# Moving the late-group and overflow bookkeeping of the adjacency build from VectorE to GpSimd and ScalarE, with a 16-bit window-offset table

A Trainium2 kernel in raw Bass, reviewed for correctness before it was run.

## The reference

~~~python
import numpy as np
import jax
import jax.numpy as jnp
def _softmax(x, axis=-1):
    return jax.nn.softmax(x, axis=axis)
def _gelu(x):
    return jax.nn.gelu(x, approximate=True)
def _silu(x):
    return jax.nn.silu(x)
def _sigmoid(x):
    return jax.nn.sigmoid(x)
def _layernorm(x, axis=-1, eps=1e-05):
    m = jnp.mean(x, axis=axis, keepdims=True)
    v = jnp.var(x, axis=axis, keepdims=True)
    return (x - m) / jnp.sqrt(v + eps)
def _scatter_add(tgt, idx, src, axis=0):
    return tgt.at[idx].add(src)
def _segment_sum(src, seg, n):
    return jax.ops.segment_sum(src, seg, n)
kernel_name = 'mk_gnn_preln_d2_gnn_r8_b4a96e'
def setup_inputs(seed: int=0):
    np.random.seed(seed)
    _w = jnp.asarray
    def _rec_inputs():
        import jax
        import jax.numpy as jnp
        _gk = jax.random.key(seed)
        x = -7.329e-05 + 0.9999 * jax.random.normal(jax.random.fold_in(_gk, 1), (1250, 1024), jnp.float32)
        src = jax.random.randint(jax.random.fold_in(_gk, 2), (40000,), 0, 1250, jnp.int32)
        dst = jnp.minimum((1250 * jax.random.uniform(jax.random.fold_in(_gk, 3), (40000,)) ** 2.0).astype(jnp.int32), 9999)
        _o = jnp.argsort(dst, stable=True)
        src = src[_o]
        dst = dst[_o]
        edge_weight = -0.000130211 + 0.031236 * jax.random.normal(jax.random.fold_in(_gk, 13), (40000,), jnp.float32)
        return (x, src, dst, edge_weight)
    x, src, dst, edge_weight = _rec_inputs()
    def _L0_gnn_setup():
        import jax, jax.numpy as jnp
        import numpy as np
        INDIM = 1024
        OUTDIM = 1024
        NNZ = 8192
        N = 6250
        key = jax.random.key(seed)
        k1, k2, k3, k4, k5 = jax.random.split(key, 5)
        x = jax.random.normal(k1, (N, INDIM), dtype=jnp.float32)
        stdv = np.sqrt(6.0 / (INDIM + OUTDIM))
        nnz_weight = jax.random.uniform(k2, (NNZ,), dtype=jnp.float32, minval=-stdv, maxval=stdv)
        bias = jax.random.normal(k3, (OUTDIM,), dtype=jnp.float32) * 0.02
        row = jax.random.randint(k4, (NNZ,), 0, OUTDIM, dtype=jnp.int64)
        col = jax.random.randint(k5, (NNZ,), 0, INDIM, dtype=jnp.int64)
        edge_index = jnp.stack([row, col])
        return {'x': x, 'nnz_weight': nnz_weight, 'bias': bias, 'edge_index': edge_index}
    _L0_gnn_all = _L0_gnn_setup()
    _L0_gnn_in = {k: v for k, v in _L0_gnn_all.items() if k in ('bias',)}
    del _L0_gnn_all
    def _L1_gnn_setup():
        import jax, jax.numpy as jnp
        import numpy as np
        N_NODES = 3125
        N_EDGES = 50000
        D = 1024
        def _sage_layer(h, edge_src, edge_dst, deg_inv, W_self, W_neigh, b):
            msg = h[edge_src]
            agg = jax.ops.segment_sum(msg, edge_dst, num_segments=h.shape[0])
            mean = agg * deg_inv[:, None]
            return h @ W_self + mean @ W_neigh + b
        key = jax.random.key(seed)
        ks = jax.random.split(key, 8)
        s = 1.0 / np.sqrt(D)
        return {'x': jax.random.normal(ks[0], (N_NODES, D), dtype=jnp.float32), 'edge_src': jax.random.randint(ks[1], (N_EDGES,), 0, N_NODES, dtype=jnp.int32), 'edge_dst': jax.random.randint(ks[2], (N_EDGES,), 0, N_NODES, dtype=jnp.int32), 'W_self0': jax.random.normal(ks[3], (D, D), dtype=jnp.float32) * s, 'W_neigh0': jax.random.normal(ks[4], (D, D), dtype=jnp.float32) * s, 'b0': jnp.zeros((D,), dtype=jnp.float32), 'W_self1': jax.random.normal(ks[5], (D, D), dtype=jnp.float32) * s, 'W_neigh1': jax.random.normal(ks[6], (D, D), dtype=jnp.float32) * s, 'b1': jnp.zeros((D,), dtype=jnp.float32)}
    _L1_gnn_all = _L1_gnn_setup()
    _L1_gnn_in = {k: v for k, v in _L1_gnn_all.items() if k in ('W_self0', 'W_neigh0', 'b0', 'W_self1', 'W_neigh1', 'b1')}
    del _L1_gnn_all
    return {'x': x, 'src': src, 'dst': dst, 'edge_weight': edge_weight, 'L0_gnn_bias': _L0_gnn_in['bias'], 'L1_gnn_W_self0': _L1_gnn_in['W_self0'], 'L1_gnn_W_neigh0': _L1_gnn_in['W_neigh0'], 'L1_gnn_b0': _L1_gnn_in['b0'], 'L1_gnn_W_self1': _L1_gnn_in['W_self1'], 'L1_gnn_W_neigh1': _L1_gnn_in['W_neigh1'], 'L1_gnn_b1': _L1_gnn_in['b1']}
def reference(x, src, dst, edge_weight, L0_gnn_bias, L1_gnn_W_self0, L1_gnn_W_neigh0, L1_gnn_b0, L1_gnn_W_self1, L1_gnn_W_neigh1, L1_gnn_b1):
    import jax
    import jax.numpy as jnp
    def _L0_gnn_ref(x, nnz_weight, bias, edge_index):
        import jax, jax.numpy as jnp
        import numpy as np
        INDIM = 1024
        OUTDIM = 1024
        NNZ = 8192
        N = 6250
        row, col = (edge_index[0], edge_index[1])
        W = jnp.zeros((OUTDIM, INDIM), dtype=nnz_weight.dtype).at[row, col].add(nnz_weight)
        return x @ W.T + bias
    def _L1_gnn_ref(x, edge_src, edge_dst, W_self0, W_neigh0, b0, W_self1, W_neigh1, b1):
        import jax, jax.numpy as jnp
        import numpy as np
        N_NODES = 3125
        N_EDGES = 50000
        D = 1024
        def _sage_layer(h, edge_src, edge_dst, deg_inv, W_self, W_neigh, b):
            msg = h[edge_src]
            agg = jax.ops.segment_sum(msg, edge_dst, num_segments=h.shape[0])
            mean = agg * deg_inv[:, None]
            return h @ W_self + mean @ W_neigh + b
        N = x.shape[0]
        deg = jax.ops.segment_sum(jnp.ones_like(edge_dst, dtype=x.dtype), edge_dst, num_segments=N)
        deg_inv = 1.0 / jnp.maximum(deg, 1.0)
        h = jax.nn.relu(_sage_layer(x, edge_src, edge_dst, deg_inv, W_self0, W_neigh0, b0))
        out = _sage_layer(h, edge_src, edge_dst, deg_inv, W_self1, W_neigh1, b1)
        return out
    edge_index = jnp.stack([src, dst])
    h = jnp.maximum(_layernorm(x, axis=-1), 0.0)
    x = x + _L0_gnn_ref(h, edge_weight, L0_gnn_bias, edge_index)
    h = jnp.maximum(_layernorm(x, axis=-1), 0.0)
    x = x + _L1_gnn_ref(h, src, dst, L1_gnn_W_self0, L1_gnn_W_neigh0, L1_gnn_b0, L1_gnn_W_self1, L1_gnn_W_neigh1, L1_gnn_b1)
    return x
_drawn_inputs = setup_inputs
def setup_inputs(seed=0):
    import zlib
    import numpy as np
    out = dict(_drawn_inputs(seed))
    spreads = {'L1_gnn_b0': (0.0, 0.1), 'L1_gnn_b1': (0.0, 0.1)}
    factors = {'L0_gnn_bias': 2.896}
    for name, (base, spread) in spreads.items():
        noise = np.random.default_rng([zlib.crc32(name.encode()), seed]).standard_normal(out[name].shape)
        drawn = base * np.exp(spread * noise) if base else spread * noise
        out[name] = jnp.asarray(drawn.astype(out[name].dtype))
    for name, factor in factors.items():
        out[name] = (out[name] * factor).astype(out[name].dtype)
    return out
~~~

## The kernel before

This version passed the check below.

Parts that the change does not touch are left out, as marked.

~~~python
from contextlib import ExitStack
import concourse.bass as bass
from concourse import mybir
F32 = mybir.dt.float32
F32R = mybir.dt.float32r
BF16 = mybir.dt.bfloat16
U16 = mybir.dt.uint16
I16 = mybir.dt.int16
I32 = mybir.dt.int32
ALU = mybir.AluOpType
ACT = mybir.ActivationFunctionType
AX_X = mybir.AxisListType.X
P = 128
N = 1250
F = 1024
E = 40000
NT = 128
TN = -(-N // NT)
NL = N - NT * (TN - 1)
KT = F // P
HF = F // 2
HK = KT // 2
EP = 125
GC = 8
NG = E // (EP * GC)
WD = 10
AW = 50
WW = 64
TW = F // NT
KA = WD * TN
KW = WD * TW
LS = KA + 3 * KW
WDS = [4] * 12 + [6] * 8 + [8] * 7 + [WD] * 13
SHARED = [8, 8, 4, 2, 2, 2] + [1] * 34
SHARES = (8, 4, 2)
TIERS = sorted(set(WDS))[1:]
LATE = 37
LG = NG - LATE
EARLY_STARTS = [(j, c) for j in range(LATE) for c in range(0, GC, SHARED[j])]
STARTS = EARLY_STARTS + [(j, c) for j in range(LATE, NG) for c in range(GC)]
NWIN = len(STARTS)
NP = N + AW
NW = F + WW
NK = -(-N // WD) + 1
TC = 4 * NT
NR = 6
NQ = 6
NV = 4
OFFW, BASEW, COLS = 0, 8, 12
LOADS = 16
NZ = 4
FIRST = 8
BASES = {0: range(4, 12), 1: range(12, 20), 2: range(20, 28), 3: range(28, LATE)}
TURN_STATS = 8
OV = WD
WAITED_FOR = 5
NCONST = 13
NLATER = 3 * len(set(WDS)) + 1
SETS = [(0, 8), (8, 11), (11, 13), (13, 15), (15, 17)] + [(j, j + 1) for j in range(17, LATE)]
SET_OF = {j: w for w, (a, b) in enumerate(SETS) for j in range(a, b)}
TURN_ADDS = 40
MIX_ADDS = 21
LAST_ADDS = 2 * MIX_ADDS // 3
LATE_AT = 2
COUNTED_AT = [7, 8, 9, 19, 20, 21, 22, 23, 24, 25]
SUMMED_UP = {v + 2: k for k, v in enumerate(COUNTED_AT)}
AT_TOP = 29
MEAN_AT = 5
EPS = 1e-5
EXACT = 4096
MAGIC = 1.5 * 2.0 ** 23
NX = 4
ROWS_AT = 10
H0_AT = (14, 16)
H0_HI_AT = 19
LAST_UNITS = 2
OLD_AT = 6
EARLY = NG // 2
EARLY_STEPS = 5
NS = 4
STEPS = 7
PAIRS = TN // 2
VL = STEPS * PAIRS
VT = 2 * VL
OL = 2 * TN
WB = 2 * HK
LEFT = [[(0, 0)], [(0, 1)], [(1, 0), (1, 1)], [(0, 0)], [(1, 1)], [(0, 0), (1, 0)], [(0, 1)]]
RIGHT = [(0, 0), (1, 0), (0, 0), (1, 1), (1, 0), (0, 1), (1, 1)]
RIGHT_FIRST = {2: (0, 1), 5: (1, 1)}
LEFT_SUMS = (2, 3, 5, 6)
RIGHT_SUMS = (2, 3, 4, 5)
BLOCKS_AT = [(0, 2), (2, 4), (4, 6), (6, 8), (8, 8)]
NR_A = 3
HALF_A = PAIRS * NT // 2
NS_G = 4
NO = 4
NX1 = NO + 2
LAST = HF // 2
WIDENED = {0: (0, 0), 1: (0, 1), 4: (1, 1)}
SUMMED = (2, 3, 6)
OUT_OF_P = {1: (0, 0), 6: (1, 0), 5: (1, 1), 4: (0, 1)}
RIGHT_A = {0: "B11", 1: "B21", 2: "T1", 3: "T2", 4: "T4", 5: "T3", 6: "B22"}
BANKS_A = {0: 0, 1: 0, 3: 1, 2: 2, 6: 2, 5: 3, 4: 3}
# ... lines 104 to 108 left out
A_SEQ = by_pairs(0, 1) + [(3, i) for i in range(PAIRS)] + by_pairs(2, 6) + by_pairs(5, 4)
AT_STEP = {step: u for u, step in enumerate(A_SEQ)}
OUTS = [(u, OUT_OF_P[p][0], i + PAIRS * OUT_OF_P[p][1]) for u, (p, i) in enumerate(A_SEQ) if p in OUT_OF_P]
OUT_STEP = [u for u, half, n in OUTS]
OUT_AT = {u: o for o, u in enumerate(OUT_STEP)}
NTH_OUT = {(half, n): o for o, (u, half, n) in enumerate(OUTS)}
FREED_BY = {PAIRS * BANKS_A[p] + i: OUT_AT[u] for u, (p, i) in enumerate(A_SEQ) if p in (1, 6, 4)}
HIGHS = [("B11", k) for k in range(PAIRS)] + [("B21", k) for k in range(3)]
# ... lines 117 to 119 left out
LOWS = [("B11", k) for k in range(PAIRS)] + [("T1", 0), ("T1", 1)] + [("T2", k) for k in range(PAIRS)]
LOWS += [("T1", k) for k in range(2, PAIRS)] + [(what, k) for what in ("B22", "T3", "T4") for k in range(PAIRS)]
SUMS_G = [(what, k) for k in range(PAIRS) for what in ("T1", "T2")] + [("T4", k) for k in range(3)]
SUMS_G += [("T4", 3), ("T3", 0), ("T4", 4), ("T3", 1)] + [("T3", k) for k in range(2, PAIRS)]
GROUP_ENDS = [2 * PAIRS, 3 * PAIRS, 5 * PAIRS]
# ... lines 125 to 132 left out
UNITS = units_of_windows()
NS_A = len(UNITS)
UNITS += [[(j, c) for c in range(b, b + GC // 2)] for j in range(LATE, NG) for b in (0, GC // 2)]
UNIT_OF = {start: (n, pos) for n, unit in enumerate(UNITS) for pos, start in enumerate(unit)}
NTH = {start: w for w, start in enumerate(STARTS)}
IN_MIXING = TURN_ADDS + MIX_ADDS * TN
FIRST_ADD = [0] + [TURN_ADDS + MIX_ADDS * i for i in range(TN)]
FIRST_ADD += [IN_MIXING + (len(EARLY_STARTS) - IN_MIXING) * v // (LATE_AT + 1) for v in range(LATE_AT + 2)]
FIRST_ADD += [len(EARLY_STARTS) + GC * u for u in range(1, LG)] + [NWIN - GC // 2, NWIN]
def build_program(nc, x, x_cols, dst, src_cols, dst_cols, weight_cols, L0_gnn_bias, L1_gnn_W_self0, L1_gnn_W_neigh0,
# ... lines 143 to 145 left out
    x1b_d = nc.dram_tensor("x1b_scratch", (TN, NT, F), F32, kind="Internal").ap()
    asum_d = nc.dram_tensor("asum_scratch", (NS_A, P, AW * TN), U16, kind="Internal").ap()
    prod_d = [[nc.dram_tensor(f"prod{layer}{which}_scratch", (2, TN, NT, HF), F32, kind="Internal").ap()
               for which in "gs"] for layer in range(2)]
    hT_d = [nc.dram_tensor(f"hT{layer}_scratch", (TN, P, KT, NT), F32, kind="Internal").ap() for layer in range(2)]
    with ctx:
        def sb(name, shape, dt, scope=ctx):
            return scope.enter_context(nc.sbuf_tensor(name, shape, dt))
        def sem(name):
            return ctx.enter_context(nc.semaphore(name))
        bank = [ctx.enter_context(nc.psum_tensor(f"bank{i}", [P, 512], F32)) for i in range(8)]
        AT = sb("AT", [P, NP * TN], U16)
# ... lines 158 to 170 left out
        rstd = sb("rstd", [NT, 2, TN], F32)
        tab_a = sb("tab_a", [1, NG * GC], I32)
        iota = sb("iota", [EP, P], BF16)
        key2_late = sb("key2_late", [EP, LG, GC, 2], BF16)
        slo2_late = sb("slo2_late", [EP, LG, GC, 2], BF16)
        build = ExitStack()
        asum = sb("asum", [P, NV, AW * TN], U16, build)
        tab = sb("tab", [1, NG, GC], I32, build)
        tab_w = sb("tab_w", [1, NG], I32, build)
        tab_o = sb("tab_o", [1, NG * GC], I32, build)
        more = sb("more", [1, NG, 2], I32, build)
        mores = sb("mores", [1, 1], I32, build)
        dst_g = sb("dst_g", [NG, GC, EP], I32, build)
        src_c = sb("src_c", [EP, NG, GC], I32, build)
        dst_c = sb("dst_c", [EP, NG, GC], I32, build)
        w_c = sb("w_c", [EP, NG, GC], F32, build)
        low = sb("low", [NG, GC], F32, build)
        first = sb("first", [NG, GC], F32, build)
        shared = sb("shared", [NG, len(SHARES), GC], F32, build)
        alone = sb("alone", [NG, len(SHARES)], F32, build)
        narrow = sb("narrow", [NG, 1], F32, build)
        base_w = sb("base_w", [NG, 1], F32, build)
        base_d = sb("base_d", [NG, NG], F32, build)
        base_2 = sb("base_2", [NG, 2], F32, build)
        base_r = sb("base_r", [NG, 2, NG], F32, build)
        not_in = sb("not_in", [NG, 2, NG], F32, build)
        tier_of = sb("tier_of", [EP, NG], F32, build)
        limit = sb("limit", [NG, 1], F32, build)
        shift = sb("shift", [NG, GC], F32, build)
        tab_g = sb("tab_g", [NG, COLS], I32, build)
        tens = sb("tens", [NG, EP], F32R, build)
        firsts_d = sb("firsts_d", [NG, NG, GC], F32R, build)
        furthest = sb("furthest", [EP, NG], F32, build)
        tab_s = sb("tab_s", [NG, GC], I32, build)
        general = sb("general", [NG, 1], F32, build)
        general_d = sb("general_d", [NG, LG], F32, build)
        tab_ag = sb("tab_ag", [NG, GC], I32, build)
        widest = sb("widest", [NG, 1], F32, build)
        further = sb("further", [NG, 1], F32, build)
        before = sb("before", [NG, NG], F32, build)
# ... lines 211 to 223 left out
        R = sb("R", [EP, NR, GC, P], BF16, build)
        L = sb("L", [EP, NQ, GC, LS], BF16, build)
# ... lines 226 to 242 left out
        T = sb("T", [P, WB, HF], F32, products)
        S = sb("S", [P, PAIRS, HF], F32, products)
# ... lines 245 to 280 left out
        WT = [v.rearrange("p (b n) -> p b n", b=KT) for v in (WThi, WTlo[:, :])]
# ... lines 282 to 297 left out
        def wait_low(eng, layer, what, k):
            if what == "B21":
                eng.wait_ge(s_low_b21, PAIRS * layer + k + 1)
            else:
                eng.wait_ge(s_low_g, len(LOWS) * layer + LOWS.index((what, k)) + 1)
        def sum_made(layer, what, k):
            return len(SUMS_G) * layer + SUMS_G.index((what, k)) + 1
# ... lines 305 to 658 left out
        def _(sp):
# ... lines 660 to 702 left out
            def load_b11(layer, k):
# ... lines 704 to 708 left out
                if k >= 2:
                    wait_low(sp, layer, "B11", k - 2)
                sp.dma_start(base[:, k % 2, :], prod_d[layer][0][0, k]).then_inc(s_gl[k % 2], 16)
            def load_staged(layer, what, k):
                at = staged_at(what, k)
# ... lines 714 to 752 left out
                    sp.dma_start(x1_tile(o), x1b_d[n][:, HF * half:HF * (half + 1)]).then_inc(s_sl[o % NO], 16)
            def load_bias(layer):
                if layer == 0:
                    sp.wait_ge(s_x1, TN)
                else:
                    sp.wait_ge(s_ag, AT_STEP[(5, PAIRS - 1)] + 1)
                sp.dma_start(b0[0:NT, :], (L1_gnn_b1 if layer else L1_gnn_b0).rearrange("(a d) -> a d", a=1)
                             .to_broadcast([NT, F])).then_inc(s_b0, 16)
            sp.wait_ge(s_tab, 1)
            sp.dma_start(tab_o[:, :], tab_g[:, OFFW:OFFW + GC]).then_inc(s_tabo, 16)
            sp.wait_ge(s_tabg, 2)
            sp.dma_start(tab_w[:, :], tab_g[:, BASEW:BASEW + 1]).then_inc(s_tabw, 16)
            sp.dma_start(tab_a[:, :], tab_ag[:, :]).then_inc(s_tabd, 16)
            for i in range(NX - 1):
                load_x(sp, i)
            sp.wait_ge(s_start, 1)
            sp.dma_start(tab[:, :, :], tab_s[:, :]).then_inc(s_tabs, 16)
            for n in range(NS_A):
                sp.wait_ge(s_asum, n + 1)
# ... lines 772 to 783 left out
            load_x(sp, NX - 1)
            sp.dma_start(bias[:, :], L0_gnn_bias.rearrange("(a d) -> a d", a=1).to_broadcast([NT, F])).then_inc(s_vec, 16)
            for c in range(NS):
                load_block(c)
# ... lines 788 to 844 left out
        def _(pool):
            pool.memset(alone[:, :], 0.0).then_inc(s_alone, 1)
            pool.memset(narrow[:, :], float(WD - WDS[0])).then_inc(s_alone, 1)
            pool.memset(ident[:, :], 0.0).then_inc(s_const, 1)
            pool.memset(tens[:, :].bitcast(F32), float(TN)).then_inc(s_const, 1)
            pool.memset(ones[:, :], 1.0).then_inc(s_const, 1)
            pool.memset(one[:, :], 1.0).then_inc(s_const, 1)
            pool.memset(not_in[:, :, :], 0.0).then_inc(s_const, 1)
            pool.wait_ge(s_alone, 2)
            for n, share in enumerate(SHARES):
                pool.affine_select(out=alone[:, n:n + 1], in_=alone[:, n:n + 1], compare_op=ALU.is_gt,
                                   fill=float(4 * N), base=sum(s >= share for s in SHARED), pattern=[[0, 1]],
                                   channel_multiplier=-1).then_inc(s_alone, 1)
            pool.wait_ge(s_const, 5)
            pool.affine_select(out=ident[:, :], in_=ident[:, :], compare_op=ALU.not_equal, fill=1.0, base=0,
                               pattern=[[-1, P]], channel_multiplier=1).then_inc(s_const, 1)
            for n, at_least in enumerate((ALU.is_ge, ALU.is_gt)):
                pool.affine_select(out=not_in[:, n, :], in_=not_in[:, n, :], compare_op=at_least, fill=float(4 * N),
                                   base=0, pattern=[[1, NG]], channel_multiplier=-1).then_inc(s_const, 1)
            pool.wait_ge(s_const, 8)
            for a, b in SETS:
                if b > a + 1:
                    pool.affine_select(out=not_in[:, 0, a:b], in_=not_in[:, 0, a:b], compare_op=ALU.is_ge, fill=0.0,
                                       base=-b, pattern=[[0, b - a]], channel_multiplier=1).then_inc(s_sets, 1)
                    pool.affine_select(out=not_in[:, 1, a:b], in_=not_in[:, 1, a:b], compare_op=ALU.is_gt,
                                       fill=float(4 * N), base=a, pattern=[[0, b - a]], channel_multiplier=-1) \
# ... lines 871 to 875 left out
            def places_of(wd, s, e, at):
                return pool.iota(places[wd][:, at:at + wd * (e - s)].rearrange("p (d s) -> p d s", s=e - s),
                                 [[TN, wd], [1, e - s]], base=s, channel_multiplier=0,
                                 allow_small_or_imprecise_dtypes=True)
            places_of(WDS[0], 0, TW, 0).then_inc(s_const, 1)
            places_of(WDS[0], TW, TN, TW * WDS[0]).then_inc(s_const, 1)
            for tier, wd in enumerate(TIERS):
                pool.wait_ge(s_alone, 2 + len(SHARES) + tier)
                pool.affine_select(out=narrow[:, :], in_=narrow[:, :], compare_op=ALU.is_gt,
                                   fill=float(WD - wd), base=sum(w < wd for w in WDS), pattern=[[0, 1]],
                                   channel_multiplier=-1).then_inc(s_alone, 1)
            pool.wait_ge(s_made, 1)
            pool.memset(before[:, :], 0.0).then_inc(s_later, 1)
            pool.iota(skip[:, :], [[KA, NK]], base=0, channel_multiplier=0,
                      allow_small_or_imprecise_dtypes=True).then_inc(s_later, 1)
            for wd in TIERS:
                places_of(wd, 0, TW, 0).then_inc(s_later, 1)
                places_of(wd, TW, TN, TW * wd).then_inc(s_later, 1)
            for wd in sorted(set(WDS)):
                a = WDS.index(wd)
                pool.memset(tier_of[:, a:a + WDS.count(wd)], float(TN * (WD - wd))).then_inc(s_later, 1)
            pool.wait_ge(s_later, 1)
            pool.affine_select(out=before[:, :], in_=before[:, :], compare_op=ALU.is_ge, fill=1.0, base=0,
                               pattern=[[-1, NG]], channel_multiplier=1).then_inc(s_later, 1)
            a_bases = []
            def add_asums(slot, first=0, last=None):
                for j, c in adds_in(slot)[first:last]:
                    n, pos = UNIT_OF[(j, c)]
# ... lines 904 to 1024 left out
        def _(act):
# ... lines 1026 to 1043 left out
            def columns_and_mean(i):
# ... lines 1045 to 1048 left out
                act.wait_ge(s_less, i - 1)
                act.activation(mean[:, i % 2, :], ident[:, :], ACT.Copy, scale=less[:, 0, i:i + 1]).then_inc(s_mean, 1)
            def normalize_x1(i):
                act.wait_ge(s_norm, i + 1)
# ... lines 1053 to 1070 left out
            act.wait_ge(s_edge[3], 16)
            act.copy(w2[:, :, :, 0, :], twice(w_c[:, :, :], NG)).then_inc(s_wc, 1)
            act.wait_ge(s_key, 1)
            act.copy(slo2[:, :, :, :], twice(slo[:, :, :], NG)).then_inc(s_twice, 1)
            act.wait_ge(s_low, 2)
            act.copy(tab_g[:, BASEW:COLS], base_w[:, :].to_broadcast([NG, COLS - BASEW])).then_inc(s_tabg, 1)
            act.activation(tab_ag[:, :], first[:, :], ACT.Copy, scale=float(TN // 2)).then_inc(s_tabg, 1)
            act.wait_ge(s_wp, 1)
            act.copy(w2[:, :, :, 1, :], twice(rest[:, :, :], NG)).then_inc(s_wc, 1)
            act.wait_ge(s_key, 2)
            act.copy(key2[:, 0:FIRST, :, :], twice(key[:, 0:FIRST, :], FIRST)).then_inc(s_twice, 1)
            act.wait_ge(s_wp, 2)
            act.copy(w2[:, 0:FIRST, :, 2, :], twice(rest[:, 0:FIRST, :], FIRST)).then_inc(s_wc, 1)
            act.copy(w2[:, FIRST:NG, :, 2, :], twice(rest[:, FIRST:NG, :], NG - FIRST)).then_inc(s_wc, 1)
            act.copy(key2[:, FIRST:NG, :, :], twice(key[:, FIRST:NG, :], NG - FIRST)).then_inc(s_twice, 1)
            act.copy(slo2_late[:, :, :, :], twice(slo[:, LATE:NG, :], LG)).then_inc(s_slate, 1)
            act.memzero(Wnat[:, :]).then_inc(s_zw, 1)
            act.memzero(zeros[:, quarter:4 * quarter]).then_inc(s_zat, 1)
            act.wait_ge(s_const, NCONST)
            act.wait_ge(s_tabw, 16)
            for j in range(LATE):
# ... lines 1092 to 1103 left out
                    act.wait_ge(s_unit, n + 1)
                    if n >= NV:
                        act.wait_ge(s_ad[n % NV], used(n - NV, NV))
                    for to, sums in zip(in_order(asum[:, n % NV, 0:unit_cols(n)]),
                                        parted(a_bank(n)[:, 0:unit_cols(n)], WDS[j])):
                        last = act.copy(to, sums)
                    last.then_inc(s_asum, 1)
                if j % LOADS == 0:
                    bases = load(act, tab_w[0:1, j:min(j + LOADS, LATE)], 0, F)
                if j + 1 < SETS[SET_OF[j]][1]:
                    continue
                act.wait_ge(s_wadd, SET_OF[j] + 1)
                for tiles in halves_of_tiles if j == LATE - 1 else [slice(0, TW)]:
                    act.copy(W3[:, tiles, bass.ds(bases[j % LOADS], WW)], by_tile(w_bank(j))[:, tiles, :]).then_inc(s_w, 1)
            for j in range(2 * KT):
                if j == TURN_STATS + 2:
                    columns_and_mean(2)
                    root_of(0, 2)
                act.wait_ge(s_wt, j + 1)
                act.copy(wt_part(WT[0], j), turn_bank(j)[:, 0:TC]).then_inc(s_wthi, 1)
            h0_hi(1)
            for n in range(NS_A - NV, NS_A):
# ... lines 1126 to 1135 left out
            def block_hi(c):
# ... lines 1137 to 1145 left out
                elif b == 0 and t >= 1:
                    act.wait_ge(s_mm, TN + PAIRS * (t - 1))
                act.copy(slot[t % 2][:, 0, HF * b:HF * (b + 1)], block_source(c)).then_inc(s_whi, 1)
            def operand_hi(v):
                layer, p, i = parts(v)
# ... lines 1151 to 1154 left out
                act.wait_ge(s_mm, TN + v - 2 if v >= 3 else TN - 1)
                act.copy(split_tile(v, 0), source(v)).then_inc(s_ohi, 1)
            for what, i in mix_order()[EARLY_STEPS:]:
                if what == "A":
# ... lines 1159 to 1183 left out
            def widen(layer, u):
# ... lines 1185 to 1192 left out
                elif p == 5:
                    wait_sum(act, 0, AT_STEP[(3, i)])
                act.copy(Ax[:, u % NR_A, :], left_of(p, i)).then_inc(s_ax, 1)
            def right_hi(layer, what, k):
                if what == "B11":
# ... lines 1198 to 1321 left out
        def _(pe):
# ... lines 1323 to 1339 left out
            def sums_of_W(j):
                q, r = j % NQ, j % NR
                for c in range(GC):
# ... lines 1343 to 1345 left out
                    for part in range(3):
                        last = pe.matmul(w_bank(j)[:, bass.ds(offsets[c - c % SHARED[j]], kw(j))], row,
                                         L[:, q, c, ka(j) + kw(j) * part:ka(j) + kw(j) * (part + 1)],
                                         start=False, stop=j == LATE - 1 and c == GC - 1 and part == 2)
                last.then_inc(s_wadd if j == LATE - 1 else s_used, 1)
            def old_W(w):
                j = SETS[w][1] - 1
# ... lines 1353 to 1366 left out
                return last
            def spread_mean(i):
                pe.wait_ge(s_mean, i - 1)
                if i >= 4:
                    pe.wait_ge(s_sub, i - 3)
                pe.matmul(mean_bank(i), all_ones[:, :], mean[:, i % 2, :], start=True, stop=True).then_inc(s_t0, 1)
            def further_rows():
                pe.wait_ge(s_later, NLATER)
                pe.wait_ge(s_spread, 1)
                row = bank[7][0:1, :]
                pe.matmul(row[:, 0:NG], further[:, :], ident[0:NG, 0:NG], start=True, stop=True)
                pe.matmul(row[:, NG:2 * NG], further[:, :], before[:, :], start=True, stop=True)
                pe.matmul(general_sums(), ones[:, 0:EP], general_d[:, :], start=True, stop=True)
                pe.matmul(row[:, 2 * NG:2 * NG + 1], further[:, :], ones[:, 0:1], start=True, stop=True) \
                    .then_inc(s_row, 1)
            def turn_h0_half(b):
                pe.wait_ge(s_h0, 1)
                for k in range(KT // 2 * b, KT // 2 * (b + 1)):
                    last = pe.transpose(bank[6 + b][:, NT * (k % 4):NT * (k % 4 + 1)], xh[:, 0, P * k:P * (k + 1)],
                                        ident[0:NT, 0:NT])
                if b == 1:
                    last.then_inc(s_t0, 1)
            offsets, base_of = [], {}
            def load_places(j):
                at = GC * j
                offsets[:] = load(pe, tab_o[0:1, at:at + 1 if SHARED[j] == GC else at + GC], 0, (WW - WD) * TW)
                if j in BASES:
                    base_of.update(zip(BASES[j], load(pe, tab_w[0:1, BASES[j].start:BASES[j].stop], 0, F)))
            for j in range(LATE):
                w = SET_OF[j]
                if j == 3:
                    pe.wait_ge(s_far, 1)
                    pe.transpose(furthest_turned(), furthest[:, :], ident[0:EP, 0:EP]).then_inc(s_fart, 1)
                if j == 0:
                    zero_W(0)
                    pe.wait_ge(s_tabo, 16)
                    pe.wait_ge(s_tabw, 16)
                if j <= WAITED_FOR:
                    load_places(j)
                pe.wait_ge(s_made, 2 * j + 2)
# ... lines 1407 to 1440 left out
            MIX_PARTS = ((0, 0), (1, 0), (0, 1))
# ... lines 1442 to 1449 left out
            def first_mix_step(k):
                pe.wait_ge(s_wthi, 2 * k + 2)
                pe.wait_ge(s_wtlo, 2 * k + 2)
                return mix_step(0, k)
            pe.wait_ge(s_w, len(SETS))
            pe.wait_ge(s_asum, NS_A)
            turn_weights(0)
            pe.wait_ge(s_w, len(SETS) + 1)
            for k in range(KT):
                if k > 0:
# ... lines 1460 to 1607 left out
        def _(dve):
            chained = [0]
            def tick(ins):
                chained[0] += 1
                ins.then_inc(s_dve, 1)
                return chained[0]
            def link(ins):
                dve.wait_ge(s_dve, tick(ins))
            dve.wait_ge(s_edge[0], 16)
            link(dve.tensor_reduce(low[:, :], dst_g[:, :, :], AX_X, ALU.min))
# ... lines 1618 to 1623 left out
            tile_done = tick(dve.tensor_scalar(tile_of[:, :, :], src_c[:, :, :], NT.bit_length() - 1, None,
                                               ALU.logical_shift_right))
            dve.wait_ge(s_dve, low_done)
            dve.wait_ge(s_const, 8)
            dve.tensor_tensor(base_d[:, :], ident[0:NG, 0:NG], base_w[:, :].to_broadcast([NG, NG]), ALU.mult) \
                .then_inc(s_bases, 1)
            dve.wait_ge(s_alone, 2 + len(SHARES))
            def least_of(n, share):
                each = [NG, GC // share, share]
# ... lines 1633 to 1636 left out
            least = tick(least_of(0, SHARES[0]))
            dve.wait_ge(s_dve, least)
            least = tick(least_of(1, SHARES[1]))
            dve.wait_ge(s_based, 1)
            dve.wait_ge(s_sets, 2 * sum(b > a + 1 for a, b in SETS))
            based = tick(dve.tensor_tensor(base_r[:, :, :], bank[7][0:NG, 0:NG].unsqueeze(1).to_broadcast([NG, 2, NG]),
                                           not_in[:, :, :], ALU.add))
            dve.wait_ge(s_dve, least)
            least = tick(least_of(2, SHARES[2]))
            dve.wait_ge(s_dve, based)
            based = tick(dve.tensor_reduce(base_2[:, :], base_r[:, :, :], AX_X, ALU.min))
            dve.wait_ge(s_dve, tile_done)
            dve.scalar_tensor_tensor(out=slo[:, :, :], in0=tile_of[:, :, :], scalar=-float(NT), in1=src_c[:, :, :],
                                     op0=ALU.mult, op1=ALU.add).then_inc(s_key, 1)
            dve.wait_ge(s_dve, based)
            link(dve.tensor_scalar(limit[:, :], base_2[:, 0:1], float(F), float(2 * N), ALU.is_ge, ALU.mult))
            link(dve.scalar_tensor_tensor(out=limit[:, :], in0=base_2[:, 0:1], scalar=float(WW - WD), in1=limit[:, :],
                                          op0=ALU.add, op1=ALU.add))
            dve.tensor_scalar(base_w[:, :], base_2[:, 0:1], float(F), None, ALU.min).then_inc(s_low, 1)
            dve.wait_ge(s_dve, least)
            dve.tensor_scalar(first[:, :], first[:, :], limit[:, 0:1], base_2[:, 1:2], ALU.min, ALU.min).then_inc(s_low, 1)
            dve.wait_ge(s_low, 2)
            shifted = tick(dve.tensor_scalar(shift[:, :], first[:, :], base_w[:, 0:1], float(WW - WD), ALU.subtract, ALU.min))
            dve.scalar_tensor_tensor(out=firsts_d[:, :, :], in0=ident[0:NG, 0:NG].unsqueeze(2).to_broadcast([NG, NG, GC]),
                                     scalar=1.0, in1=first[:, :].unsqueeze(1).to_broadcast([NG, NG, GC]),
                                     op0=ALU.mult, op1=ALU.mult).then_inc(s_spans, 1)
            dve.wait_ge(s_dve, shifted)
            dve.tensor_scalar(tab_g[:, OFFW:OFFW + GC], shift[:, :], float(TW), None, ALU.mult).then_inc(s_tab, 1)
            dve.wait_ge(s_edge[3], 16)
            dve.wait_ge(s_wc, 1)
            dve.tensor_tensor(rest[:, :, :], w_c[:, :, :], w2[:, :, :, 0, 0], ALU.subtract).then_inc(s_wp, 1)
            dve.wait_ge(s_edge[2], 16)
            placed = tick(dve.scalar_tensor_tensor(out=whole[:, :, :], in0=dst_c[:, :, :], scalar=float(TN),
                                                   in1=tile_of[:, :, :], op0=ALU.mult, op1=ALU.add))
            dve.wait_ge(s_span, 1)
            dve.wait_ge(s_dve, placed)
            dve.tensor_tensor(key[:, :, :], whole[:, :, :], firsts_of_edges(), ALU.subtract).then_inc(s_key, 1)
            dve.wait_ge(s_wc, 2)
            dve.wait_ge(s_wp, 1)
            dve.tensor_tensor(rest[:, :, :], rest[:, :, :], w2[:, :, :, 1, 0], ALU.subtract).then_inc(s_wp, 1)
            dve.wait_ge(s_const, NCONST)
            def moments(t, which, i):
# ... lines 1679 to 1682 left out
                if which == 0:
                    dve.tensor_scalar(less[:, 0, i:i + 1], mv[:, 0, i, 0:1], -1.0, None, ALU.mult).then_inc(s_less, 1)
                dve.tensor_scalar(var[:, which, i:i + 1], mv[:, which, i, 1:2], EPS, None, ALU.add).then_inc(s_var, 1)
            def inverse_std(which, i):
                dve.wait_ge(s_std, order_of_std[("AB"[which], i)] + 1)
# ... lines 1688 to 1725 left out
            def group_rows(j):
# ... lines 1727 to 1734 left out
                if j == WDS.index(TIERS[0]):
                    dve.wait_ge(s_later, NLATER)
                hot_keys(L[:, j % NQ, :, 0:ka(j)], key2[:, j, :, :], places[WDS[j]][:, :]).then_inc(s_hot, 1)
                if j > 0:
                    hot_rows(R[:, j % NR, :, :], slo2[:, j, :, :]).then_inc(s_made, 1)
                if j == 0:
                    dve.wait_ge(s_wc, 3)
                if j == FIRST:
                    dve.wait_ge(s_wc, 4)
                dve.wait_ge(s_hot, j + 1)
                weigh(j % NQ, w2[:, j, :, :, :].rearrange("p c r t -> p (c r) t"), WDS[j]).then_inc(s_made, 1)
            def span_of_groups(j, before):
                if j == 0:
                    return tick(dve.tensor_scalar(general[:, :], base_w[:, :], float(F), float(WD * TN), ALU.is_lt,
                                                  ALU.mult))
                if j == 2:
                    dve.tensor_reduce(furthest[:, :], key[:, :, :], AX_X, ALU.max).then_inc(s_far, 1)
                    return before
                dve.wait_ge(s_dve, before)
                if j == 1:
                    return tick(dve.tensor_scalar(general_d[:, :], ident[0:NG, LATE:NG], general[:, 0:1], None, ALU.mult))
                if j == 3:
                    return tick(dve.tensor_reduce(general[:, :], general_d[:, :], AX_X, ALU.add))
                if j == 4:
                    dve.wait_ge(s_alone, 2 + len(SHARES) + len(TIERS))
                    return tick(dve.scalar_tensor_tensor(out=narrow[:, :], in0=general[:, :], scalar=1.0 / TN,
                                                         in1=narrow[:, :], op0=ALU.mult, op1=ALU.add))
                if j == 5:
                    dve.tensor_scalar(tab_s[:, :], first[:, :], narrow[:, 0:1], None, ALU.subtract).then_inc(s_start, 1)
                    dve.wait_ge(s_fart, 1)
                    return tick(dve.tensor_reduce(widest[:, :], furthest_turned(), AX_X, ALU.max))
                if j == 6:
                    return tick(dve.scalar_tensor_tensor(out=widest[:, :], in0=narrow[:, :], scalar=float(TN),
                                                         in1=widest[:, :], op0=ALU.mult, op1=ALU.add))
                if j == 7:
                    return tick(dve.tensor_scalar(further[:, :], widest[:, :], 1.0 / KA, 0.5 / KA - 0.5, ALU.mult, ALU.add))
                dve.tensor_scalar(further[:, :], further[:, :], MAGIC, MAGIC, ALU.add, ALU.subtract).then_inc(s_spread, 1)
                return before
            def integers():
                dve.wait_ge(s_row, 1)
                dve.wait_ge(s_later, NLATER)
                dve.tensor_copy(more[0:1, :, :].rearrange("p b r -> p r b"),
                                bank[7][0:1, 0:2 * NG].rearrange("p (r b) -> p r b", r=2)).then_inc(s_rng, 1)
                dve.tensor_copy(mores[0:1, :], bank[7][0:1, 2 * NG:2 * NG + 1]).then_inc(s_rng, 1)
                dve.tensor_copy(tier_of[:, LATE:NG], general_sums())
                dve.tensor_tensor(key2_late[:, :, :, :], twice(key[:, LATE:NG, :], LG),
                                  general_sums().unsqueeze(2).unsqueeze(3).to_broadcast([EP, LG, GC, 2]), ALU.add)
            for j in range(LATE):
                group_rows(j)
                if j <= 8:
                    before_it = span_of_groups(j, 0 if j == 0 else before_it)
                if j == 14:
                    integers()
            h0_lo(0)
            dve.wait_ge(s_asum, NS_A - LAST_UNITS)
            for n in range(NS_A - LAST_UNITS, NS_A):
                dve.wait_ge(s_unit, n + 1)
                dve.wait_ge(s_ad[n % NV], used(n - NV, NV))
                for to, sums in zip(in_order(asum[:, n % NV, 0:unit_cols(n)]),
                                    parted(a_bank(n)[:, 0:unit_cols(n)], WD)):
                    last = dve.tensor_copy(to, sums)
                last.then_inc(s_asum, 1)
            dve.wait_ge(s_tabs, 16)
            dve.wait_ge(s_rng, 2)
            total = count_of_further(dve)
            dve.wait_ge(s_w, len(SETS) + 1)
            dve.wait_ge(s_asum, NS_A)
            dve.wait_ge(s_zat, 1)
            dve.sem_inc(s_ma, 1)
            place = dve.alloc_register("place")
            place_w = dve.alloc_register("place_w")
            def one_more(b, k, n):
                dve.tensor_scalar(keyw[:, :, :], key[:, bass.ds(b, 1), :].rearrange("p b c -> p (b c)")
                                  .unsqueeze(2).to_broadcast([EP, GC, 2]),
                                  skip[:, bass.ds(k, 1)], tier_of[:, bass.ds(b, 1)], ALU.subtract, ALU.add).then_inc(s_mk, 1)
                hot_rows(R[:, 0, :, :], slo2[:, bass.ds(b, 1), :, :].rearrange("p b c t -> p (b c) t"))
                dve.wait_ge(s_mk, 2 * n - 1)
                hot_keys(L[:, 0, :, 0:KA], keyw[:, :, :], places[WD][:, :]).then_inc(s_mk, 1)
                dve.wait_ge(s_mk, 2 * n)
                weigh(0, w2[:, bass.ds(b, 1), :, :, :].rearrange("p b c r t -> p (b c r) t"), WD).then_inc(s_ml, 1)
                firsts = load(dve, tab[0:1, bass.ds(b, 1), :].rearrange("p b c -> p (b c)"), -WD, N - 1)
                dve.wait_ge(s_ms, n)
# ... lines 1817 to 1850 left out
            for what, i in mix_order()[EARLY_STEPS:]:
# ... lines 1852 to 1861 left out
                elif what == "B":
# ... lines 1863 to 1880 left out
                    dve.scalar_tensor_tensor(out=less[:, 1, i:i + 1], in0=mv[:, 1, i, 0:1], scalar=-1.0,
                                             in1=rstd[:, 1, i:i + 1], op0=ALU.mult, op1=ALU.mult).then_inc(s_norm, 1)
            def late_rows(u):
                if u == 0:
# ... lines 1885 to 1889 left out
            def count_edges(k):
                if k == 0:
                    dve.wait_ge(s_at, NWIN)
                if k >= 2:
                    dve.wait_ge(s_deg, k - 1)
                dve.tensor_reduce(degs[:, k % 2, :], ATd[:, NT * k:NT * (k + 1), :], AX_X, ALU.add).then_inc(s_degs, 1)
            def sub_products(v):
                layer, p, i = parts(v)
# ... lines 1898 to 2130 left out
_INS = ["x", "x_cols", "dst", "src_cols", "dst_cols", "weight_cols", "L0_gnn_bias", "L1_gnn_W_self0", "L1_gnn_W_neigh0",
        "L1_gnn_b0", "L1_gnn_W_self1", "L1_gnn_W_neigh1", "L1_gnn_b1"]
def kernel(**inputs):
# ... lines 2134 to 2143 left out
    for name in _INS:
        a = np.ascontiguousarray(laid[name])
        arrays[f"in_{name}"] = a
        args.append(nc.dram_tensor(f"in_{name}", a.shape, mybir.dt.from_np(a.dtype), kind="ExternalInput").ap())
    result = nc.dram_tensor("out_0", (N, F), F32, kind="ExternalOutput").ap()
# ... lines 2149 to 2152 left out
~~~

## The change

The change takes small serial steps off VectorE while it builds one-hot rows for the edge groups. GpSimd now computes the general-case marks, the narrowing and the start table, and ScalarE copies the overflow counts out of PSUM. The remaining "furthest" chain on VectorE runs at groups 2, 11 and 12, with TensorE's transpose at group 8 and its row sums at group 12. The PE window offsets move into their own 16-bit table, and the late keys are formed after the group loop.

~~~diff
--- before.py
+++ after.py
@@ -69,9 +69,12 @@
 EPS = 1e-5
 EXACT = 4096
 MAGIC = 1.5 * 2.0 ** 23
 NX = 4
-ROWS_AT = 10
+FURTHEST_AT = 8
+WIDEST_AT = 11
+COUNTS_AT = 13
+ROWS_AT = 12
 H0_AT = (14, 16)
 H0_HI_AT = 19
 LAST_UNITS = 2
 OLD_AT = 6
@@ -176,9 +179,9 @@
         build = ExitStack()
         asum = sb("asum", [P, NV, AW * TN], U16, build)
         tab = sb("tab", [1, NG, GC], I32, build)
         tab_w = sb("tab_w", [1, NG], I32, build)
-        tab_o = sb("tab_o", [1, NG * GC], I32, build)
+        tab_o = sb("tab_o", [1, NG * GC], U16, build)
         more = sb("more", [1, NG, 2], I32, build)
         mores = sb("mores", [1, 1], I32, build)
         dst_g = sb("dst_g", [NG, GC, EP], I32, build)
         src_c = sb("src_c", [EP, NG, GC], I32, build)
@@ -197,8 +200,9 @@
         tier_of = sb("tier_of", [EP, NG], F32, build)
         limit = sb("limit", [NG, 1], F32, build)
         shift = sb("shift", [NG, GC], F32, build)
         tab_g = sb("tab_g", [NG, COLS], I32, build)
+        tab_go = sb("tab_go", [NG, GC], U16, build)
         tens = sb("tens", [NG, EP], F32R, build)
         firsts_d = sb("firsts_d", [NG, NG, GC], F32R, build)
         furthest = sb("furthest", [EP, NG], F32, build)
         tab_s = sb("tab_s", [NG, GC], I32, build)
@@ -758,9 +762,9 @@
                     sp.wait_ge(s_ag, AT_STEP[(5, PAIRS - 1)] + 1)
                 sp.dma_start(b0[0:NT, :], (L1_gnn_b1 if layer else L1_gnn_b0).rearrange("(a d) -> a d", a=1)
                              .to_broadcast([NT, F])).then_inc(s_b0, 16)
             sp.wait_ge(s_tab, 1)
-            sp.dma_start(tab_o[:, :], tab_g[:, OFFW:OFFW + GC]).then_inc(s_tabo, 16)
+            sp.dma_start(tab_o[:, :], tab_go[:, :]).then_inc(s_tabo, 16)
             sp.wait_ge(s_tabg, 2)
             sp.dma_start(tab_w[:, :], tab_g[:, BASEW:BASEW + 1]).then_inc(s_tabw, 16)
             sp.dma_start(tab_a[:, :], tab_ag[:, :]).then_inc(s_tabd, 16)
             for i in range(NX - 1):
@@ -883,8 +887,20 @@
                 pool.wait_ge(s_alone, 2 + len(SHARES) + tier)
                 pool.affine_select(out=narrow[:, :], in_=narrow[:, :], compare_op=ALU.is_gt,
                                    fill=float(WD - wd), base=sum(w < wd for w in WDS), pattern=[[0, 1]],
                                    channel_multiplier=-1).then_inc(s_alone, 1)
+            done = 2 + len(SHARES) + len(TIERS)
+            pool.wait_ge(s_low, 2)
+            pool.tensor_scalar(general[:, :], base_w[:, :], float(F), float(WD), ALU.is_lt, ALU.mult).then_inc(s_alone, 1)
+            pool.wait_ge(s_alone, done + 1)
+            pool.affine_select(out=general[:, :], in_=general[:, :], compare_op=ALU.is_ge, fill=0.0, base=-LATE,
+                               pattern=[[0, 1]], channel_multiplier=1).then_inc(s_alone, 1)
+            pool.wait_ge(s_alone, done + 2)
+            pool.tensor_scalar(general_d[:, :], ident[0:NG, LATE:NG], general[:, 0:1], float(TN), ALU.mult, ALU.mult) \
+                .then_inc(s_alone, 1)
+            pool.tensor_tensor(narrow[:, :], narrow[:, :], general[:, :], ALU.add).then_inc(s_alone, 1)
+            pool.wait_ge(s_alone, done + 4)
+            pool.tensor_scalar(tab_s[:, :], first[:, :], narrow[:, 0:1], None, ALU.subtract).then_inc(s_start, 1)
             pool.wait_ge(s_made, 1)
             pool.memset(before[:, :], 0.0).then_inc(s_later, 1)
             pool.iota(skip[:, :], [[KA, NK]], base=0, channel_multiplier=0,
                       allow_small_or_imprecise_dtypes=True).then_inc(s_later, 1)
@@ -1109,8 +1125,15 @@
                         last = act.copy(to, sums)
                     last.then_inc(s_asum, 1)
                 if j % LOADS == 0:
                     bases = load(act, tab_w[0:1, j:min(j + LOADS, LATE)], 0, F)
+                if j == COUNTS_AT:
+                    act.wait_ge(s_row, 1)
+                    act.wait_ge(s_later, NLATER)
+                    act.copy(more[0:1, :, :].rearrange("p b r -> p r b"),
+                             bank[7][0:1, 0:2 * NG].rearrange("p (r b) -> p r b", r=2)).then_inc(s_rng, 1)
+                    act.copy(mores[0:1, :], bank[7][0:1, 2 * NG:2 * NG + 1]).then_inc(s_rng, 1)
+                    act.copy(tier_of[:, LATE:NG], general_sums()).then_inc(s_rng, 1)
                 if j + 1 < SETS[SET_OF[j]][1]:
                     continue
                 act.wait_ge(s_wadd, SET_OF[j] + 1)
                 for tiles in halves_of_tiles if j == LATE - 1 else [slice(0, TW)]:
@@ -1372,16 +1395,19 @@
                 pe.matmul(mean_bank(i), all_ones[:, :], mean[:, i % 2, :], start=True, stop=True).then_inc(s_t0, 1)
             def further_rows():
                 pe.wait_ge(s_later, NLATER)
                 pe.wait_ge(s_spread, 1)
+                pe.wait_ge(s_alone, 2 + len(SHARES) + len(TIERS) + 3)
                 row = bank[7][0:1, :]
                 pe.matmul(row[:, 0:NG], further[:, :], ident[0:NG, 0:NG], start=True, stop=True)
                 pe.matmul(row[:, NG:2 * NG], further[:, :], before[:, :], start=True, stop=True)
                 pe.matmul(general_sums(), ones[:, 0:EP], general_d[:, :], start=True, stop=True)
                 pe.matmul(row[:, 2 * NG:2 * NG + 1], further[:, :], ones[:, 0:1], start=True, stop=True) \
                     .then_inc(s_row, 1)
             def turn_h0_half(b):
                 pe.wait_ge(s_h0, 1)
+                if b == 1:
+                    pe.wait_ge(s_rng, 3)
                 for k in range(KT // 2 * b, KT // 2 * (b + 1)):
                     last = pe.transpose(bank[6 + b][:, NT * (k % 4):NT * (k % 4 + 1)], xh[:, 0, P * k:P * (k + 1)],
                                         ident[0:NT, 0:NT])
                 if b == 1:
@@ -1393,9 +1419,9 @@
                 if j in BASES:
                     base_of.update(zip(BASES[j], load(pe, tab_w[0:1, BASES[j].start:BASES[j].stop], 0, F)))
             for j in range(LATE):
                 w = SET_OF[j]
-                if j == 3:
+                if j == FURTHEST_AT:
                     pe.wait_ge(s_far, 1)
                     pe.transpose(furthest_turned(), furthest[:, :], ident[0:EP, 0:EP]).then_inc(s_fart, 1)
                 if j == 0:
                     zero_W(0)
@@ -1660,9 +1686,9 @@
             dve.scalar_tensor_tensor(out=firsts_d[:, :, :], in0=ident[0:NG, 0:NG].unsqueeze(2).to_broadcast([NG, NG, GC]),
                                      scalar=1.0, in1=first[:, :].unsqueeze(1).to_broadcast([NG, NG, GC]),
                                      op0=ALU.mult, op1=ALU.mult).then_inc(s_spans, 1)
             dve.wait_ge(s_dve, shifted)
-            dve.tensor_scalar(tab_g[:, OFFW:OFFW + GC], shift[:, :], float(TW), None, ALU.mult).then_inc(s_tab, 1)
+            dve.tensor_scalar(tab_go[:, :], shift[:, :], float(TW), None, ALU.mult).then_inc(s_tab, 1)
             dve.wait_ge(s_edge[3], 16)
             dve.wait_ge(s_wc, 1)
             dve.tensor_tensor(rest[:, :, :], w_c[:, :, :], w2[:, :, :, 0, 0], ALU.subtract).then_inc(s_wp, 1)
             dve.wait_ge(s_edge[2], 16)
@@ -1743,49 +1769,34 @@
                     dve.wait_ge(s_wc, 4)
                 dve.wait_ge(s_hot, j + 1)
                 weigh(j % NQ, w2[:, j, :, :, :].rearrange("p c r t -> p (c r) t"), WDS[j]).then_inc(s_made, 1)
             def span_of_groups(j, before):
-                if j == 0:
-                    return tick(dve.tensor_scalar(general[:, :], base_w[:, :], float(F), float(WD * TN), ALU.is_lt,
-                                                  ALU.mult))
                 if j == 2:
+                    dve.wait_ge(s_key, 2)
                     dve.tensor_reduce(furthest[:, :], key[:, :, :], AX_X, ALU.max).then_inc(s_far, 1)
                     return before
-                dve.wait_ge(s_dve, before)
-                if j == 1:
-                    return tick(dve.tensor_scalar(general_d[:, :], ident[0:NG, LATE:NG], general[:, 0:1], None, ALU.mult))
-                if j == 3:
-                    return tick(dve.tensor_reduce(general[:, :], general_d[:, :], AX_X, ALU.add))
-                if j == 4:
-                    dve.wait_ge(s_alone, 2 + len(SHARES) + len(TIERS))
-                    return tick(dve.scalar_tensor_tensor(out=narrow[:, :], in0=general[:, :], scalar=1.0 / TN,
-                                                         in1=narrow[:, :], op0=ALU.mult, op1=ALU.add))
-                if j == 5:
-                    dve.tensor_scalar(tab_s[:, :], first[:, :], narrow[:, 0:1], None, ALU.subtract).then_inc(s_start, 1)
+                if j == WIDEST_AT:
                     dve.wait_ge(s_fart, 1)
                     return tick(dve.tensor_reduce(widest[:, :], furthest_turned(), AX_X, ALU.max))
-                if j == 6:
-                    return tick(dve.scalar_tensor_tensor(out=widest[:, :], in0=narrow[:, :], scalar=float(TN),
-                                                         in1=widest[:, :], op0=ALU.mult, op1=ALU.add))
-                if j == 7:
-                    return tick(dve.tensor_scalar(further[:, :], widest[:, :], 1.0 / KA, 0.5 / KA - 0.5, ALU.mult, ALU.add))
-                dve.tensor_scalar(further[:, :], further[:, :], MAGIC, MAGIC, ALU.add, ALU.subtract).then_inc(s_spread, 1)
+                dve.wait_ge(s_dve, before)
+                if j == WIDEST_AT + 1:
+                    dve.wait_ge(s_alone, 2 + len(SHARES) + len(TIERS) + 4)
+                    before = tick(dve.scalar_tensor_tensor(out=widest[:, :], in0=narrow[:, :], scalar=float(TN),
+                                                           in1=widest[:, :], op0=ALU.mult, op1=ALU.add))
+                    dve.wait_ge(s_dve, before)
+                    before = tick(dve.tensor_scalar(further[:, :], widest[:, :], 1.0 / KA, 0.5 / KA - 0.5,
+                                                    ALU.mult, ALU.add))
+                    dve.wait_ge(s_dve, before)
+                    dve.tensor_scalar(further[:, :], further[:, :], MAGIC, MAGIC, ALU.add, ALU.subtract) \
+                        .then_inc(s_spread, 1)
                 return before
-            def integers():
-                dve.wait_ge(s_row, 1)
-                dve.wait_ge(s_later, NLATER)
-                dve.tensor_copy(more[0:1, :, :].rearrange("p b r -> p r b"),
-                                bank[7][0:1, 0:2 * NG].rearrange("p (r b) -> p r b", r=2)).then_inc(s_rng, 1)
-                dve.tensor_copy(mores[0:1, :], bank[7][0:1, 2 * NG:2 * NG + 1]).then_inc(s_rng, 1)
-                dve.tensor_copy(tier_of[:, LATE:NG], general_sums())
-                dve.tensor_tensor(key2_late[:, :, :, :], twice(key[:, LATE:NG, :], LG),
-                                  general_sums().unsqueeze(2).unsqueeze(3).to_broadcast([EP, LG, GC, 2]), ALU.add)
             for j in range(LATE):
                 group_rows(j)
-                if j <= 8:
-                    before_it = span_of_groups(j, 0 if j == 0 else before_it)
-                if j == 14:
-                    integers()
+                if j in (2, WIDEST_AT, WIDEST_AT + 1):
+                    before_it = span_of_groups(j, 0 if j == 2 else before_it)
+            dve.wait_ge(s_rng, 3)
+            dve.tensor_tensor(key2_late[:, :, :, :], twice(key[:, LATE:NG, :], LG),
+                              tier_of[:, LATE:NG].unsqueeze(2).unsqueeze(3).to_broadcast([EP, LG, GC, 2]), ALU.add)
             h0_lo(0)
             dve.wait_ge(s_asum, NS_A - LAST_UNITS)
             for n in range(NS_A - LAST_UNITS, NS_A):
                 dve.wait_ge(s_unit, n + 1)
@@ -1794,9 +1805,8 @@
                                     parted(a_bank(n)[:, 0:unit_cols(n)], WD)):
                     last = dve.tensor_copy(to, sums)
                 last.then_inc(s_asum, 1)
             dve.wait_ge(s_tabs, 16)
-            dve.wait_ge(s_rng, 2)
             total = count_of_further(dve)
             dve.wait_ge(s_w, len(SETS) + 1)
             dve.wait_ge(s_asum, NS_A)
             dve.wait_ge(s_zat, 1)
~~~

## The check

The check is the build for the chip, then a run in the instruction-level simulator with its race detector on. The run must end, and the outputs must be finite and agree with the reference within bounds. The ways it can end:

A. it passes
B. a data race: two accesses to the same memory (SBUF, PSUM or DRAM) that nothing orders, a PSUM bank conflict among them
C. a semaphore race: a wait that different increments can meet, or an increment or clear that is not ordered with a wait and can change what the wait sees
D. deadlock or hang: instructions wait on each other for ever, whether the build finds the cycle, the simulator stops, or the run times out
E. NaN or inf turns up in an output or on the way
F. wrong values: finite, but they differ from the reference by more than the check allows
G. a read of memory that was never written or still holds another tile's data, or an access out of bounds
H. the build refuses the kernel: no space, an operand or instruction that the hardware rules do not allow, or a check of the builder such as low-precision accumulation
I. the chip stops the program with an error

## The review, before the run

**`s_alone` counts.** `SHARES` has three entries and `TIERS` is [6, 8, 10], so `done` = 2 + 3 + 3 = 8.
- `general` makes the count 9, its `affine_select` 10, `general_d` 11 and `narrow` 12.
- The Pool waits `done + 1`, `done + 2` and `done + 4` cover each in-place or dependent step, the last `narrow` select included.
- PE waits for 11 before it reads `general_d`. VectorE waits for 12 before it reads `narrow`. All increments come from Pool in program order. The older `s_later` code already waited for 1 with twelve increments outstanding.

**Pool inputs.** `base_w` and `first` are final at `pool.wait_ge(s_low, 2)`. `ident` was completed under Pool's own `s_const` wait. Everything VectorE needs to reach `s_low` 2 is issued earlier on Pool, so that wait closes no cycle.

**Values.** The select keeps rows p − 37 ≥ 0, so `general` is WD or 0 on late rows and 0 elsewhere. `general_d` is then WD·TN on its diagonal, as before. `narrow` gains WD, which equals the old WD·TN·(1/TN). `tab_s` is the same integer subtraction, and SP still waits for `s_start`.

**Furthest chain.** VectorE reduces `furthest` at j = 2, now behind `s_key` 2. PE transposes at j = 8, VectorE reads at j = 11 and raises `s_spread` after `group_rows(12)`, and PE runs `further_rows` at j = 12.
- PE at 12 needs only VectorE's group 12, and VectorE at 11 needs only PE's group 8.
- Row and key buffers are six deep, so VectorE can reach group 12 once PE has finished about group 6. No cycle appears.
- The ticks inside j = 12 are each waited for.

**Bank 7.** PE writes it in `further_rows` and signals `s_row`. ScalarE waits for `s_row` at j = 13 and makes three copies, each raising `s_rng`.
- The next visible PE write to bank 7 is `turn_h0_half(1)` at j = 16, behind `pe.wait_ge(s_rng, 3)`.
- `turn_h0_half(0)` uses bank 6 and needs no such wait if `general_sums()` is elsewhere. In the passing version VectorE read it after `group_rows(14)`, with no visible order against PE's bank 6 write at j = 14, so bank 6 is unlikely.
- If `furthest_turned()` is in bank 6 or 7, its read precedes `s_spread`, which PE awaits before later writes. Its exact bank is not shown. A W bank is filled by 64·8 = 512 columns, so a shared bank there would be visible trouble. Banks 6 and 7 look reserved.

**ScalarE stall.** At j = 13 it waits for PE's group 12, and PE's group 12 should need evacuations only from earlier trips. A hidden VectorE wait at group 12 or earlier for something ScalarE makes after 13 would hang, but nothing shown suggests one.

**SBUF order.** `tier_of[:, LATE:NG]` is overwritten after `s_later` reaches NLATER = 13 and read after `s_rng` 3. `more` and `mores` are still the first two `s_rng` increments, so any remaining wait for 2 holds. `key2_late` is written without an increment, but VectorE's later `s_asum` increments and its wait for NS_A order it before its late use.

**16-bit offsets.** `shift` lies in 0..54. The set minima make `first` at least `base_w`, and `ALU.min` caps it at WW − WD. The product is at most 432, which is exact in U16. `tab_go` is fully written, the DMA has U16 on both sides, and `s_tab` and `s_tabo` order the chain. The unwritten columns of `tab_g` lose their only visible reader.

**Least trust.** `load(pe, tab_o[0:1, ...])` now fills registers from a 2-byte table through a helper that is not shown. A builder check that wants 4-byte elements would refuse it, and a raw word read would give wrong offsets. Next is the later use of the `furthest_turned()` bank.

A 0.73, B 0.07, C 0.02, D 0.05, E 0.01, F 0.03, G 0.02, H 0.06, I 0.01

Forecast: A

## The result

The version passed the check. It also gave the right result on a Trainium2 chip.

## Which parts matter

Each of these was run through the same check:

- the change without its part at lines 887 to 1113 (from `pool.wait_ge(s_made, 1)`) of the kernel before: deadlocked ("DeadlockException: Deadlock detected! / simulate(): machine quiescent with 19 timeline(s) still parked — deadlock: /   core 0 I-1407: parked on SemWait { wait: SyncWait { sync_type: semaphore, id: 129, ant_name: Some("s_built"), wait_mode: sem_ge_imm, wait_value: Some(1), wait_reg: None }, receive_overhead_ns: 8 }")
- the change without its part at lines 1747 to 1798 (from `if j == 0:`) of the kernel before: failed with a data race ("RaceCondition: Single-core race (core 0) / WRITE(general) without proper synchronization with prior op READ(general) which is Pool instruction #40, but this WRITE is only synchronized with Pool instructions through #33. / Prior Instruction I-1378 :  PL TensorTensor out=[dt.float32@narrow_set:[[1, 40], [1, 1]]] in=[dt.float32@narrow_set:[[1, 40], [1, 1]], dt.float32@general_set:[[1, 40], [1, 1]]] op=AluOpType.add  update:S[s_alone]++1")

## Why

The change passes because each moved piece has one owner and every consumer waits for that owner's last step. Two runs with a part left out show that the parts belong together.

**`general`, `general_d`, `narrow` and `tab_s` on GpSimd.** Two increments, three from `SHARES` and three from `TIERS` leave `s_alone` at 8.
- The new block raises it to 9 and 10 for `general`, 11 for `general_d` and 12 for `narrow`.
- TensorE waits for 8 + 3 = 11 before it multiplies by `general_d`. VectorE waits for 8 + 4 = 12 before it reads `narrow`.
- On VectorE the wait for 12 is already covered by its wait for `NLATER` on `s_later` in `group_rows(12)`, since Pool issues those increments after its own wait for 12. On TensorE the wait for 11 is already covered by `s_spread`, which VectorE raises after its own wait for 12.

**One owner.** With lines 1747 to 1798 left out, VectorE keeps its old writes of `general` beside the new Pool code. The detector reported "WRITE(general) without proper synchronization with prior op READ(general)". The read is Pool's `tensor_tensor` into `narrow`. The old `j == 0` and `j == 3` steps both write `general`, and the message does not say which one it caught. That the old steps are gone is therefore what keeps the move free of that race.

**The producers must be there.** With lines 887 to 1113 left out, neither the Pool block nor the ScalarE copies exist, and the run deadlocks.
- In code order, VectorE finishes `group_rows(12)` and then waits for `s_alone` 12 ahead of `.then_inc(s_spread, 1)`. The only increments past 8 stood in the missing Pool block, so it holds back `s_spread`.
- `further_rows` on TensorE waits for `s_spread`, so it waits for VectorE.
- SP waits for `s_start`, which also came only from that block, and `s_rng` 3 would never be reached either.
- The parked instruction that the tool prints waits for `s_built`. Its link to these waits is not settled. By the code as printed each missing half alone leaves a wait unmet (`s_alone` 12, or `s_rng` 3), but no run took out one without the other.

**Bank 7.** `further_rows` ends with `.then_inc(s_row, 1)`. ScalarE waits for `s_row` and makes three copies, and `pe.wait_ge(s_rng, 3)` stands before `turn_h0_half(1)` writes bank 7.
- A wait for 2 would, in the code shown, leave the copy of `general_sums()` unordered with that write if the sums lie in bank 7 (not run).
- `key2_late` now reads `tier_of[:, LATE:NG]` after `dve.wait_ge(s_rng, 3)`. A read of `general_sums()` from PSUM at its new place after the loop would have had no such protection, on the same condition (not run).

**No cycle in the new trips.** The transpose is at group 8, VectorE's maximum at 11 and `s_spread` after group 12. `R` and `L` hold six groups each, so VectorE reaches group 12 once TensorE has released group 6. Nothing it waits for at 11 or 12 comes from a later TensorE group.

**Values.** The select with `base=-LATE` keeps `general` on rows 37 to 39 only. `narrow` then gains WD on those of them whose `base_w` is below F, as it did from the old sum times `1.0 / TN`. The offset is at most 54 · 8 = 432, which `U16` holds exactly.

**Not settled.** The bank of `furthest_turned()` is not pinned down. No run set a threshold one lower.

## On a chip

The question left by the simulator, whether the schedule and the 16-bit register loads behave the same on silicon, is answered as far as the output goes: the result states that the version gave the right result on a Trainium2 chip. The Trainium skill page "GPSIMD Engine Reference" says that consecutive Pool instructions are not a barrier between the Q7 cores, but the new chain waits on `s_alone` at each dependent step. Nothing shown says how many chip runs were made or how fast they were.

## The review in hindsight

The forecast was right. The deciding step was the `s_alone` count, "the count 9, its `affine_select` 10, `general_d` 11 and `narrow` 12", matched against the waits for 11 and 12. With it went the ordering of bank 7 through `s_row` and `s_rng`. The run without lines 887 to 1113 agrees that these producers are needed.

The review's place of least trust was the `U16` table passed through `load`. The build accepted it and the results were right, so that suspicion came to nothing.

There are two real gaps. The review checked that new readers wait for Pool, but it never said that VectorE's old writes of `general` had to be gone. The race in the second run is exactly that case, and the diff's deleted `j == 0` and `j == 3` steps show it closed.

It also called the `tab_s` subtraction "the same integer subtraction" without looking at the conversion from fp32 to `I32`, which now happens on GpSimd for `tab_s` and on ScalarE for `more` and `mores`. The values are whole numbers and the outputs were right, so nothing followed from it.

## What to carry to other kernels

When work moves from one engine to another, check at least these things for each buffer: that the old engine's writes are gone, that every reader is ordered after the new owner's last write of it, and that whatever overwrites it next waits for the moved reader. Leaving the old writes in gave a data race here, and leaving the new producers out gave a deadlock whose printed waiter named another semaphore. Count the new increments on top of those the semaphore already carried.
